# A change to a kernel

A Trainium2 kernel in Tile for eight cores. Each change is traced through the code before it is run; then its result is given, and at the end why.

## The reference

~~~python
import numpy as np
import jax
import jax.numpy as jnp
def _softmax(x, axis=-1):
    return jax.nn.softmax(x, axis=axis)
def _gelu(x):
    return jax.nn.gelu(x, approximate=True)
def _silu(x):
    return jax.nn.silu(x)
def _sigmoid(x):
    return jax.nn.sigmoid(x)
def _layernorm(x, axis=-1, eps=1e-05):
    m = jnp.mean(x, axis=axis, keepdims=True)
    v = jnp.var(x, axis=axis, keepdims=True)
    return (x - m) / jnp.sqrt(v + eps)
def _scatter_add(tgt, idx, src, axis=0):
    return tgt.at[idx].add(src)
def _segment_sum(src, seg, n):
    return jax.ops.segment_sum(src, seg, n)
kernel_name = 'mk_macaron_d1_jaxref_r4_5ff95c'
def setup_float32(seed: int=0):
    np.random.seed(seed)
    _w = jnp.asarray
    def _L0_attn_setup():
        import jax, jax.numpy as jnp
        import numpy as np
        CHUNK = 32
        key = jax.random.key(0)
        ks = jax.random.split(key, 7)
        B, T, D = (4, 2048, 256)
        s = 1.0 / np.sqrt(D)
        return {'x': jax.random.normal(ks[0], (B, T, D), jnp.float32), 'W_q': jax.random.normal(ks[1], (D, D), jnp.float32) * s, 'W_k': jax.random.normal(ks[2], (D, D), jnp.float32) * s, 'W_v': jax.random.normal(ks[3], (D, D), jnp.float32) * s, 'W_g': jax.random.normal(ks[4], (D, D), jnp.float32) * s, 'W_o': jax.random.normal(ks[5], (D, D), jnp.float32) * s, 'log_decay': jax.random.normal(ks[6], (D,), jnp.float32) * 0.1}
    _L0_attn_in = _L0_attn_setup()
    def _L0_ffn_setup():
        import jax, jax.numpy as jnp
        import numpy as np
        B, N, D = (4, 1024, 256)
        E, S, F = (16, 64, 512)
        DO = 256
        EPS = 1e-05
        def _layernorm(x, g, b):
            mu = jnp.mean(x, axis=-1, keepdims=True)
            var = jnp.mean(jnp.square(x - mu), axis=-1, keepdims=True)
            return (x - mu) * jax.lax.rsqrt(var + EPS) * g + b
        key = jax.random.key(0)
        ks = jax.random.split(key, 8)
        d = {'x': jax.random.normal(ks[0], (B, N, D), dtype=jnp.float32), 'norm_g': jnp.ones((D,), jnp.float32), 'norm_b': jnp.zeros((D,), jnp.float32), 'slot_g': jnp.ones((D,), jnp.float32), 'slot_b': jnp.zeros((D,), jnp.float32), 'scale': jnp.ones((1,), jnp.float32), 'slot_embeds': jax.random.normal(ks[1], (E, S, D), jnp.float32) / np.sqrt(D), 'Wg': jax.random.normal(ks[2], (E, D, F), jnp.float32) * np.sqrt(2.0 / (D + F)), 'bg': jnp.zeros((E, F), jnp.float32), 'Wu': jax.random.normal(ks[3], (E, D, F), jnp.float32) * np.sqrt(2.0 / (D + F)), 'bu': jnp.zeros((E, F), jnp.float32), 'Wd': jax.random.normal(ks[4], (E, F, DO), jnp.float32) * np.sqrt(2.0 / (F + DO)), 'bd': jnp.zeros((E, DO), jnp.float32)}
        return d
    _L0_ffn_in = _L0_ffn_setup()
    _d = {'L0_attn_x': _L0_attn_in['x'], 'L0_attn_W_q': _L0_attn_in['W_q'], 'L0_attn_W_k': _L0_attn_in['W_k'], 'L0_attn_W_v': _L0_attn_in['W_v'], 'L0_attn_W_g': _L0_attn_in['W_g'], 'L0_attn_W_o': _L0_attn_in['W_o'], 'L0_attn_log_decay': _L0_attn_in['log_decay'], 'L0_ffn_norm_g': _L0_ffn_in['norm_g'], 'L0_ffn_norm_b': _L0_ffn_in['norm_b'], 'L0_ffn_slot_g': _L0_ffn_in['slot_g'], 'L0_ffn_slot_b': _L0_ffn_in['slot_b'], 'L0_ffn_scale': _L0_ffn_in['scale'], 'L0_ffn_slot_embeds': _L0_ffn_in['slot_embeds'], 'L0_ffn_Wg': _L0_ffn_in['Wg'], 'L0_ffn_bg': _L0_ffn_in['bg'], 'L0_ffn_Wu': _L0_ffn_in['Wu'], 'L0_ffn_bu': _L0_ffn_in['bu'], 'L0_ffn_Wd': _L0_ffn_in['Wd'], 'L0_ffn_bd': _L0_ffn_in['bd']}
    _x0 = _d['L0_attn_x']
    _d['L0_attn_x'] = jax.random.normal(jax.random.fold_in(jax.random.key(0), 1), (4, 2048, 256), dtype=_x0.dtype)
    del _x0
    return _d
def reference_float32(L0_attn_x, L0_attn_W_q, L0_attn_W_k, L0_attn_W_v, L0_attn_W_g, L0_attn_W_o, L0_attn_log_decay, L0_ffn_norm_g, L0_ffn_norm_b, L0_ffn_slot_g, L0_ffn_slot_b, L0_ffn_scale, L0_ffn_slot_embeds, L0_ffn_Wg, L0_ffn_bg, L0_ffn_Wu, L0_ffn_bu, L0_ffn_Wd, L0_ffn_bd):
    def _L0_attn_ref(x, W_q, W_k, W_v, W_g, W_o, log_decay):
        import jax, jax.numpy as jnp
        import numpy as np
        CHUNK = 32
        B, T, D = x.shape
        C = CHUNK
        nc = T // C
        Q = x @ W_q.T
        K = x @ W_k.T
        V = x @ W_v.T
        decay = jax.lax.stop_gradient(jax.nn.sigmoid(log_decay[0]))
        pos = jnp.arange(C, dtype=x.dtype)
        diff = pos[:, None] - pos[None, :]
        mask = jnp.where(diff >= 0, decay ** diff, jnp.zeros((), x.dtype))
        Qc = Q.reshape(B, nc, C, D)
        Kc = K.reshape(B, nc, C, D)
        Vc = V.reshape(B, nc, C, D)
        S = jnp.einsum('bncd,bnkd->bnck', Qc, Kc) * mask
        O = jnp.einsum('bnck,bnkd->bncd', S, Vc).reshape(B, T, D)
        gate = jax.nn.sigmoid(x @ W_g.T)
        out = gate * O @ W_o.T + x
        return out
    def _L0_ffn_ref(x, norm_g, norm_b, slot_g, slot_b, scale, slot_embeds, Wg, bg, Wu, bu, Wd, bd):
        import jax, jax.numpy as jnp
        import numpy as np
        B, N, D = (4, 1024, 256)
        E, S, F = (16, 64, 512)
        DO = 256
        EPS = 1e-05
        def _layernorm(x, g, b):
            mu = jnp.mean(x, axis=-1, keepdims=True)
            var = jnp.mean(jnp.square(x - mu), axis=-1, keepdims=True)
            return (x - mu) * jax.lax.rsqrt(var + EPS) * g + b
        x = _layernorm(x, norm_g, norm_b)
        se = _layernorm(slot_embeds, slot_g, slot_b) * scale
        logits = jnp.einsum('bnd,esd->bnes', x, se)
        dispatch = jax.nn.softmax(logits, axis=1)
        combine = jax.nn.softmax(logits.reshape(x.shape[0], x.shape[1], -1), axis=-1)
        slots = jnp.einsum('bnd,bnes->besd', x, dispatch)
        gate = jax.nn.gelu(jnp.einsum('besd,edf->besf', slots, Wg) + bg[None, :, None, :], approximate=False)
        up = jnp.einsum('besd,edf->besf', slots, Wu) + bu[None, :, None, :]
        eout = jnp.einsum('besf,efo->beso', gate * up, Wd) + bd[None, :, None, :]
        eout = eout.reshape(eout.shape[0], -1, eout.shape[-1])
        return jnp.einsum('bns,bso->bno', combine, eout)
    x = L0_attn_x
    x = x + 0.5 * _L0_ffn_ref(_layernorm(x, axis=-1), L0_ffn_norm_g, L0_ffn_norm_b, L0_ffn_slot_g, L0_ffn_slot_b, L0_ffn_scale, L0_ffn_slot_embeds, L0_ffn_Wg, L0_ffn_bg, L0_ffn_Wu, L0_ffn_bu, L0_ffn_Wd, L0_ffn_bd)
    x = x + _L0_attn_ref(_layernorm(x, axis=-1), L0_attn_W_q, L0_attn_W_k, L0_attn_W_v, L0_attn_W_g, L0_attn_W_o, L0_attn_log_decay)
    x = x + 0.5 * _L0_ffn_ref(_layernorm(x, axis=-1), L0_ffn_norm_g, L0_ffn_norm_b, L0_ffn_slot_g, L0_ffn_slot_b, L0_ffn_scale, L0_ffn_slot_embeds, L0_ffn_Wg, L0_ffn_bg, L0_ffn_Wu, L0_ffn_bu, L0_ffn_Wd, L0_ffn_bd)
    return x
_drawn_inputs = setup_float32
def setup_float32(seed=0):
    import zlib
    import numpy as np
    out = dict(_drawn_inputs(seed))
    spreads = {'L0_ffn_norm_g': (1.0, 0.2),
     'L0_ffn_norm_b': (0.0, 0.1),
     'L0_ffn_slot_g': (1.0, 0.2),
     'L0_ffn_slot_b': (0.0, 0.1),
     'L0_ffn_bg': (0.0, 0.1),
     'L0_ffn_bu': (0.0, 0.1),
     'L0_ffn_bd': (0.0, 0.1)}
    factors = {}
    for name, (base, spread) in spreads.items():
        noise = np.random.default_rng([zlib.crc32(name.encode()), seed]).standard_normal(out[name].shape)
        drawn = base * np.exp(spread * noise) if base else spread * noise
        out[name] = jnp.asarray(drawn.astype(out[name].dtype))
    for name, factor in factors.items():
        out[name] = (out[name] * factor).astype(out[name].dtype)
    return out
def setup_inputs():
    return {k: jnp.asarray(v).astype(jnp.bfloat16) for k, v in setup_float32(0).items()}
def reference(**inputs):
    out = reference_float32(**{k: v.astype(jnp.float32) for k, v in inputs.items()})
    return jax.tree.map(lambda v: v.astype(jnp.bfloat16), out)
~~~

## The kernel

This version passes the check below. Parts that the changes do not touch are left out, as marked.

~~~python
import concourse.bass as bass
import numpy as np
from contextlib import contextmanager
import concourse.tile as tile
from concourse import mybir
from concourse.libnrt import get_dma_mask_from_physical, logical_to_physical_core_id
from concourse.libnrt import PhysicalAddress
ACT = mybir.ActivationFunctionType
OP = mybir.AluOpType
AX = mybir.AxisListType
F32 = mybir.dt.float32
BF = mybir.dt.bfloat16
ENG = mybir.EngineType
D = 256
NT = 8
EPS = 1e-5
HOP = 0.16
LOOK = 0.1
NCH = 8
def input_shard_spec():
    ab = ("core_a", "core_b")
    return {
        "L0_attn_x": (ab, "hbm", None),
        "L0_ffn_Wg": ("hbm", None, None),
        "L0_ffn_Wu": ("hbm", None, None),
        "L0_ffn_Wd": ("hbm", None, None),
        "L0_ffn_bg": ("hbm", None),
        "L0_ffn_bu": ("hbm", None),
        "L0_ffn_bd": ("hbm", None),
    }
def _peer(arm, rank):
    base = arm.logical - arm.logical % 8
    phys = logical_to_physical_core_id(base + rank, arm.node_id_4)
    pa = PhysicalAddress.from_phys(phys)
    mask = get_dma_mask_from_physical(arm.pa.phys, phys)
    return dict(pid=pa.pnc, routing_id=pa.rid, dma_engine_mask=mask)
class _Op:
    __slots__ = ("eng", "fn", "dur", "lat", "deps", "idx", "start", "end", "prio", "succ", "nb")
def _is_ap(v):
    return hasattr(v, "tensor") and hasattr(v, "ap") and hasattr(v, "offset")
# ... lines 41 to 49 left out
    idx = np.zeros(1, dtype=np.int64)
    for st, n in dims[1:]:
        idx = (idx[:, None] + st * np.arange(n)[None, :]).reshape(-1)
    idx = np.unique(idx + off) * sz // 2
    if sz == 4:
        idx = np.concatenate([idx, idx + 1])
    return ap.tensor.name, p0 // 32, (p0 + np_ - 1) // 32, idx
class _Eng:
    def __init__(self, rec, name, real):
        self._r, self._n, self._e = rec, name, real
    def __getattr__(self, m):
        real = getattr(self._e, m)
        def call(*a, **k):
            self._r.record(self._n, m, real, a, k)
        return call
class _Rec:
    def __init__(self, tc):
        nc = tc.nc
        self.tc = tc
        self.ops = []
        self.last = {}
        self._grp = None
        self.V = _Eng(self, "DVE", nc.vector)
        self.S = _Eng(self, "ACT", nc.scalar)
        self.P = _Eng(self, "POOL", nc.gpsimd)
        self.T = _Eng(self, "PE", nc.tensor)
        self.Y = _Eng(self, "SP", nc.sync)
    def _state(self, name):
        if name not in self.last:
            self.last[name] = ({}, {})
        return self.last[name]
    def _touch(self, op, ap, write):
        b = _bytes(ap)
        if b is None:
            return
        name, q0, q1, idx = b
        wr, rd = self._state(name)
        for q in range(q0, q1 + 1):
            for g in set((idx // 2).tolist()):
# ... lines 89 to 96 left out
                else:
                    rd.setdefault(key, []).append(op.idx)
    def op(self, eng, fn, reads=(), writes=(), dur=0.1, lat=0.0, nb=0):
        o = _Op()
        o.eng, o.fn, o.dur, o.lat, o.nb = eng, fn, dur, lat, nb
        o.deps, o.idx, o.succ = set(), len(self.ops), []
        self.ops.append(o)
        for r in reads:
            self._touch(o, r, False)
        for w in writes:
            self._touch(o, w, True)
        o.deps.discard(o.idx)
        return o
# ... lines 110 to 169 left out
    def group(self):
        self._grp = []
        yield
        g, self._grp = self._grp, None
        def go():
            for c in g:
                c[0]()
        self.op("PE", go, [r for c in g for r in c[1]], [w for c in g for w in c[2]],
                sum(c[3] for c in g), g[-1][4])
    @staticmethod
    def _hop(o, q):
        if o.nb:
            return 0.0
        if o.eng == q.eng:
            return 0.0 if o.eng == "PE" else 0.13
        return HOP + o.lat
    def schedule(self):
        ops = self.ops
        for o in ops:
            for d in o.deps:
                ops[d].succ.append(o.idx)
        for o in reversed(ops):
            best = 0.0
            for s in o.succ:
                t = ops[s]
                best = max(best, self._hop(o, t) + t.prio)
            if o.nb:
                best += 2.0 + o.nb / 345e3 if o.eng != "POOL" else 0.7 + o.nb / 345e3
            o.prio = o.dur + best
        free = {}
        left = [len(o.deps) for o in ops]
        avail = {}
        ready = {}
        for o in ops:
            if not left[o.idx]:
                ready.setdefault(o.eng, []).append((0.0, o.idx))
        done = 0
        order = []
        dma = 0.0
        while done < len(ops):
            best = None
            for e, lst in ready.items():
                if not lst:
                    continue
                f = free.get(e, 0.0)
                t = max(f, min(r for r, _ in lst))
                if best is None or t < best[0]:
                    best = (t, e)
            t, e = best
            lst = ready[e]
            cand = [(-ops[i].prio, i, r) for r, i in lst if r <= t + LOOK]
            _, i, r = min(cand)
            t = max(t, r)
            lst.remove((r, i))
            o = ops[i]
            o.start, o.end = t, t + o.dur
            free[e] = o.end
            fin = o.end
            if o.nb:
                dma = max(dma, o.end + 0.7) + o.nb / 345e3
                fin = dma + (0.9 if e in ("SP", "ACT") else 0.1)
            order.append(i)
            done += 1
            for s in o.succ:
                q = ops[s]
                avail[s] = max(avail.get(s, 0.0), fin + self._hop(o, q))
                left[s] -= 1
                if not left[s]:
                    ready.setdefault(q.eng, []).append((avail[s], s))
        self.est = max(o.end for o in ops)
        return order
    def run(self):
        order = self.schedule()
        E = ENG
        with self.tc.manual_schedule(engines={E.PE, E.Activation, E.DVE, E.Pool, E.SP}):
            for i in order:
                self.ops[i].fn()
def kernel(tc, ins, outs):
    with tc.sbuf_pool(name="const", bufs=1) as cp, \
         tc.psum_pool(name="ps", bufs=1) as pp:
        _body(tc, ins, outs, cp, pp)
def _body(tc, ins, outs, cp, pp):
    nc = tc.nc
    ins = {k: v[:] for k, v in ins.items()}
    out = outs[0][:]
    slsend = [cp.tile([128, 4, 130], mybir.dt.int32, name="slsend")] * 2
    slrecv = [cp.tile([128, 4, 130], mybir.dt.int32, name=f"slrecv{k}") for k in range(2)]
    eown = [cp.tile([128, 4, 256], BF, name="eown")] * 2
    erecv = [cp.tile([128, 4, 256], BF, name=f"erecv{k}") for k in range(2)]
    orecv = cp.tile([128, NCH, 7, NT // NCH, 256], BF, name="orecv")
    osend = cp.tile([128, NT, D], BF, name="sb")
    wTa = cp.tile([128, 8, 129], mybir.dt.int32, name="wTa")
# ... lines 262 to 265 left out
    ) as cc:
        R = _Rec(tc)
# ... lines 268 to 270 left out
def _main(tc, nc, R, ins, out, cp, pp, cc, sems, slsend, slrecv, eown, erecv, orecv, osend, wTa):
    V, S, P, T, Y = R.V, R.S, R.P, R.T, R.Y
    rots = {}
    def rot(name, shape, dt, n):
        if name not in rots:
            rots[name] = [[cp.tile(shape, dt, name=f"{name}{k}") for k in range(n)], 0]
        r = rots[name]
        r[1] += 1
        return r[0][(r[1] - 1) % n]
    def const(name, shape, dt):
        return cp.tile(shape, dt, name=name)
    ps = pp.tile([128, 8, 512], F32, name="ps")
    def bank(b, lo=0, hi=512):
        return ps[:, b, lo:hi]
    def bank2(b):
        return ps[:, b:b + 2, :].rearrange("p b c -> p (b c)")
    def bankh(b, lo=0, hi=1024):
        return ps[:, b, :].bitcast(BF)[:, lo:hi]
    qn = {}
    def quarter(b):
        q = qn.get(b, 0)
        qn[b] = q + 1
        return bankh(b, (q % 4) * 256, (q % 4) * 256 + 256)
    def swap(dst, src, sem):
        box = {}
        def send():
            for arm in tc.SwitchCoreId([ENG.Pool], n=128):
                rank = arm.logical % 8
                to = _peer(arm, rank ^ 1)
                cc.remote_dma(dst, src, remote_sem=sem, **to)
                box["inc"] = bin(to["dma_engine_mask"]).count("1")
        def wait():
            cc.wait_inc(sem, box["inc"], acquire=[dst])
        s = R.op("POOL", send, [src], [], 0.5, 0.0, src.nbytes())
        w = R.op("POOL", wait, [src], [dst], 0.05)
        w.deps.add(s.idx)
        return s
    xb = const("xb", [128, NT, D], BF)
    xv = ins["L0_attn_x"].flatten_outer_dims().rearrange("(i p) d -> p i d", p=128)
    for lo, hi in ((0, 2), (2, 5), (5, 8)):
        Y.dma_start(xb[:, lo:hi, :], xv[:, lo:hi, :])
    rows = const("rows", [128, 4, D], BF)
    scl = const("scl", [128, 1], BF)
    S.dma_start(scl[:], ins["L0_ffn_scale"].unsqueeze(0).broadcast_to([128, 1]))
    for k, nm in ((0, "slot_g"), (2, "norm_g"), (3, "norm_b"), (1, "slot_b")):
        S.dma_start(rows[:, k, :], ins["L0_ffn_" + nm].unsqueeze(0).broadcast_to([128, D]))
    sb = osend
    sev = ins["L0_ffn_slot_embeds"].flatten_outer_dims()
    def load_se():
        pid = nc.sync.partition_id()
        own = nc.sync.snap(pid * 128)
        nc.sync.dma_start(sb[:, 0, :], sev[bass.ds(own, 128), :])
    R.op("SP", load_se, [], [sb[:, 0]], 1.5, 0.0, 65536)
    ldt = const("ldt", [128, 1], BF)
    Y.dma_start(ldt[:], ins["L0_attn_log_decay"][0:1].unsqueeze(0).broadcast_to([128, 1]))
    gbr = const("gbr", [4, 128], BF)
    for q, nm in enumerate(["norm_g", "norm_b"]):
        Y.dma_start(gbr[2 * q:2 * q + 2, :], ins["L0_ffn_" + nm].rearrange("(k p) -> k p", p=128))
    bdt = const("bdt", [128, 4, D], BF)
    bdv = ins["L0_ffn_bd"].rearrange("(j e) d -> e j d", e=2)
    for e in range(2):
        Y.dma_start(bdt[64 * e:64 * e + 64], bdv[e:e + 1].broadcast_to([64, 4, D]))
    bgu = const("bgu", [128, 2, 4, 128], BF)
    P.memset(bgu[:], 0.0)
    wat = {}
    for nm in ["W_q", "W_k", "W_v", "W_g", "W_o"]:
        wat[nm] = const("n" + nm, [128, 2, D], BF)
        Y.dma_start(wat[nm][:], ins["L0_attn_" + nm].rearrange("(k p) d -> p k d", p=128))
    for q, nm in enumerate(["bg", "bu"]):
        Y.dma_start(bgu[0:8, q], ins["L0_ffn_" + nm].rearrange("(j e) (f p) -> (e f) j p", e=2, p=128))
    wg = const("wg", [128, 8, 2, 512], BF)
    wu = const("wu", [128, 8, 2, 512], BF)
    wd = const("wd", [128, 4, 4, 2, 256], BF)
    ident = const("ident", [128, 128], BF)
    def mk_ident():
        g = nc.gpsimd
        g.memset(ident[:], 1.0)
        g.affine_select(out=ident[:], in_=ident[:], compare_op=OP.is_equal, fill=0.0, base=0,
                        pattern=[[-1, 128]], channel_multiplier=1)
    R.op("POOL", mk_ident, [], [ident[:]], 0.5)
    mhalf = const("mhalf", [128, NT], F32)
    P.memset(mhalf[:], -0.5)
    xh = const("xh", [128, NT, 258], BF)
    P.memset(xh[:, :, 128:129], 1.0)
    P.memset(xh[:, :, 257:258], 0.0)
    sel = const("sel", [128, 512], BF)
    def mk_sel():
        g = nc.gpsimd
        g.memset(sel[:], 1.0)
        g.affine_select(out=sel[:], in_=sel[:], compare_op=OP.is_ge, fill=0.0, base=0,
                        pattern=[[1, 512]], channel_multiplier=-64)
        g.affine_select(out=sel[:], in_=sel[:], compare_op=OP.is_ge, fill=0.0, base=63,
                        pattern=[[-1, 512]], channel_multiplier=64)
    R.op("POOL", mk_sel, [], [sel[:]], 2.0)
    def stats(srcs, a, b):
        k = len(srcs)
        st = rot("bn", [128, 4, 6], F32, 8)
        mv = rot("mv", [128, 4, 2], F32, 8)
        r = rot("r", [128, 4], F32, 8)
        t = rot("rst", [128, 4], F32, 8)
        for q, s_ in enumerate(srcs):
            V.bn_stats(st[:, q, :], s_)
            V.bn_aggr(mv[:, q, :], st[:, q, :])
        P.tensor_scalar(t[:, 0:k], mv[:, 0:k, 1], a, b, op0=OP.mult, op1=OP.add)
        P.tensor_tensor(r[:, 0:k], t[:, 0:k], mhalf[:, 0:k], op=OP.pow)
        return mv, r
    sclf = const("sclf", [128, 1], F32)
    V.tensor_copy(sclf[:], scl[:])
    GN = const("GN", [128, D], F32)
    GB = const("GB", [128, D], F32)
    BN = const("BN", [128, 258], F32)
    tb = rot("lc", [128, 1024], BF, 2)[:, 0:512].bitcast(F32)
    sg = const("sg", [128, 4], F32)
    Dm = [const(f"Dm{k}", [128, NT, 512], BF) for k in range(2)]
    P.memset(BN[:, 128:129], 0.0)
    V.scalar_tensor_tensor(GN[:], in0=rows[:, 0, :], scalar=sclf[:], in1=rows[:, 2, :],
                           op0=OP.mult, op1=OP.mult)
    V.scalar_tensor_tensor(GB[:], in0=rows[:, 0, :], scalar=sclf[:], in1=rows[:, 3, :],
                           op0=OP.mult, op1=OP.mult)
    V.tensor_reduce(sg[:, 0:1], GB[:], axis=AX.X, op=OP.add)
    V.tensor_scalar(sg[:, 1:2], sg[:, 0:1], -1.0, None, op0=OP.mult)
    V.scalar_tensor_tensor(tb[:, 0:256], in0=rows[:, 1, :], scalar=sclf[:], in1=rows[:, 3, :],
                           op0=OP.mult, op1=OP.mult)
    V.tensor_reduce(sg[:, 2:3], tb[:, 0:256], axis=AX.X, op=OP.add)
    V.scalar_tensor_tensor(tb[:, 0:256], in0=rows[:, 1, :], scalar=sclf[:], in1=rows[:, 2, :],
                           op0=OP.mult, op1=OP.mult)
    V.tensor_scalar(BN[:, 0:128], tb[:, 0:128], tb[:, 255:256], None, op0=OP.subtract)
    V.tensor_scalar(BN[:, 129:257], tb[:, 128:256], tb[:, 255:256], None, op0=OP.subtract)
    wD = const("wD", [128, 2, 512], BF)
    wm = const("wm", [128, 129], mybir.dt.int32)
    jk = const("jk", [128, D], BF)
    def wr(h, k):
        return wTa[:, 4 * h:4 * h + 4, k * 64:(k + 1) * 64].bitcast(BF)
    def cv(h):
        return wTa[:, 4 * h:4 * h + 4, 128:129].bitcast(F32)[:, :, 0]
    def se_tile(mv, r):
        se = sb[:, 0, :]
        u = Dm[0][:, 0, :].bitcast(F32)
        t = Dm[1][:].rearrange("p a b -> p (a b)")[:, 0:516].bitcast(F32)
        sm = const("sm", [128, 4], F32)
        V.scalar_tensor_tensor(u, in0=se, scalar=mv[:, 0, 0:1], in1=GN[:],
                               op0=OP.subtract, op1=OP.mult)
        V.scalar_tensor_tensor(sm[:, 1:2], in0=u[:, 255:256], scalar=-1.0, in1=r[:, 0:1],
                               op0=OP.mult, op1=OP.mult)
        V.tensor_tensor_reduce(out=jk[:], in0=se, in1=GB[:], scale=1.0, scalar=0.0,
                               op0=OP.mult, op1=OP.add, accum_out=sm[:, 0:1])
        V.scalar_tensor_tensor(sm[:, 2:3], in0=mv[:, 0, 0:1], scalar=sg[:, 1:2], in1=sm[:, 0:1],
                               op0=OP.mult, op1=OP.add)
        V.tensor_scalar(t[:, 128:129], sm[:, 2:3], r[:, 0:1], sg[:, 2:3], op0=OP.mult, op1=OP.add)
        V.tensor_copy(wm[:, 128:129].bitcast(F32), t[:, 128:129])
        S.activation(t.rearrange("p (a b) -> p a b", b=129)[:, :, 0:128],
                     u.rearrange("p (a b) -> p a b", b=128), ACT.Identity,
                     scale=r[:, 0:1], bias=sm[:, 1:2])
        wl = const("wl", [128, D], BF)
        V.tensor_tensor(wl[:], t[:, 0:256], BN[:, 0:256], op=OP.add)
        pt = quarter(7)
        for k in range(2):
            T.transpose(pt[:, k * 128:(k + 1) * 128], wl[:, k * 128:(k + 1) * 128], ident[:])
        S.copy(wm[:, 0:128].bitcast(BF), pt)
    def spread():
        def place(t, rank):
            return (4 if rank % 2 == t // 4 else 0) + t % 4
        box = set()
        def send():
            for arm in tc.SwitchCoreId([ENG.Pool], n=128):
                rank = arm.logical % 8
                tot = 0
                for x in (1, 2, 3, 4, 5, 6, 7):
                    to = _peer(arm, rank ^ x)
                    cc.remote_dma(wTa[:, place(rank, rank ^ x)], wm[:], remote_sem=sems[6], **to)
                    src = logical_to_physical_core_id(arm.logical - rank + (rank ^ x), arm.node_id_4)
                    tot += bin(get_dma_mask_from_physical(src, arm.pa.phys)).count("1")
                box.add(tot)
                me = place(rank, rank)
                nc.gpsimd.tensor_copy(wTa[:, me, 0:128].bitcast(BF), wm[:, 0:128].bitcast(BF))
                nc.gpsimd.tensor_copy(wTa[:, me, 128:129].bitcast(F32), wm[:, 128:129].bitcast(F32))
            assert len(box) == 1, box
        def wait():
            cc.wait_inc(sems[6], min(box), acquire=[wTa[:]])
        s_ = R.op("POOL", send, [wm[:]], [], 2.5, 0.0, 66048 * 7)
        w = R.op("POOL", wait, [wm[:]], [wTa[:]], 0.5)
        w.deps.add(s_.idx)
        return s_
    x1 = const("x1", [128, NT, D], F32)
    xT = const("xT", [128, NT, 2, 128], BF)
    CT = const("CT", [128, NT, 8, 128], BF)
# ... lines 457 to 460 left out
    def ffn_in(i, src, mv, r, q, pt, lb, ct_copy):
        V.tensor_scalar(
            xh[:, i, :].rearrange("p (a b) -> p a b", b=129)[:, :, 0:128],
            src.rearrange("p (a b) -> p a b", b=128),
            mv[:, q, 0:1], r[:, q:q + 1], op0=OP.subtract, op1=OP.mult)
        for k in range(2):
            T.transpose(pt[:, k * 128:(k + 1) * 128], xh[:, i, k * 128:(k + 1) * 128], ident[:])
        S.copy(xT[:, i].rearrange("p k s -> p (k s)"), pt)
        L = bank2(lb)
        for h in range(2):
            with R.group():
                for k in range(2):
                    T.matmul(L[:, h * 512:(h + 1) * 512].rearrange("p (a b) -> p a b", b=128),
                             lhsT=xT[:, i, k, :], rhs=wr(h, k), start=(k == 0), stop=(k == 1))
        lc = run if i == 0 else rot("lc", [128, 1024], BF, 2)
        V.tensor_scalar(lc[:], L, -1.0, None, op0=OP.mult, op1=OP.min,
                        accum_out=negm[:, i:i + 1])
        C = rot("C", [128, 1024], BF, 3)
        S.activation(C[:], L, ACT.Exp, bias=negm[:, i:i + 1], accum_out=csum[:, i:i + 1])
        if i:
            V.tensor_tensor(run[:], run[:], lc[:], op=OP.min)
        dst = CT[:, i].rearrange("p t n -> p (t n)")
        for ct, lo, n, copies in ct_copy:
            for st in range(lo, lo + n):
                T.transpose(ct[:, (st - lo) * 128:(st - lo + 1) * 128],
                            C[:, st * 128:(st + 1) * 128], ident[:])
            for eng, a, b in copies:
                eng(dst[:, a:b], ct[:, a - lo * 128:b - lo * 128])
    dum = const("dum", [128, 2], F32)
    def ffn_mid(f):
        rr = rot("rr", [128, NT], F32, 2)
        rB = rot("rB", [128, NT], BF, 2)
        rS = rot("rS", [128, NT], F32, 2)
        for h in range(2):
            pt = bankh(4, h * 512, h * 512 + 512)
            hs = slice(4 * h, 4 * h + 4)
            for q in range(4):
                st = 4 * h + q
                T.transpose(pt[:, q * 128:(q + 1) * 128], run[:, st * 128:(st + 1) * 128], ident[:])
            V.tensor_reduce(rS[:, hs], pt.rearrange("p (t n) -> p t n", t=4), axis=AX.X, op=OP.min)
            V.tensor_tensor(rB[:, hs], rS[:, hs], cv(h), op=OP.add)
            for q in range(4):
                T.matmul(ps[0:1, 5, q * 128:(q + 1) * 128] if h == 0 else ps[0:1, 6, q * 128:(q + 1) * 128],
                         lhsT=rB[:, 4 * h + q:4 * h + q + 1], rhs=ident[:], start=True, stop=True)
            (V.tensor_copy if h == 0 else S.copy)(wD[0:1, h, :], ps[0:1, 5 + h, :])
        V.tensor_copy(rr[:], rB[:])
        nd = 0
        for h in range(2):
            for g in range(4):
                L = bank2((0, 2, 6)[nd % 3])
                nd += 1
                for q in range(2):
                    i = 2 * g + q
                    with R.group():
                        T.matmul(L[:, q * 512:(q + 1) * 512].rearrange("p (a b) -> p a b", b=128),
                                 lhsT=xT[:, i, 0, :], rhs=wr(h, 0), start=True, stop=False)
                        T.matmul(L[:, q * 512:(q + 1) * 512], lhsT=xT[:, i, 1, :],
                                 rhs=wD[:, h, :], start=False, stop=True)
                S.activation(Dm[h][:, 2 * g:2 * g + 2, :].rearrange("p q s -> p (q s)"), L, ACT.Exp)
            if h == 0:
                for j in range(4):
                    acc = bank(4 + j % 2)
                    with R.group():
                        for i in range(NT):
                            T.matmul(acc[:, 0:257], lhsT=Dm[0][:, i, j * 128:(j + 1) * 128],
                                     rhs=xh[:, i, 0:257], start=(i == 0), stop=(i == NT - 1))
                    V.tensor_copy(slsend[f][:, j, 0:128].bitcast(BF).rearrange("p (a b) -> p a b", b=128),
# ... lines 528 to 606 left out
    def combine(f, i, b, split):
        acc = bank(b, 0, 256)
        def part(sts):
            with R.group():
                for st in sts:
                    src = eown[f] if st >= 4 else erecv[f]
                    T.matmul(acc, lhsT=CT[:, i, st, :], rhs=src[:, st % 4, :],
                             start=(st == 4), stop=(st == 3))
        if split:
            part((4, 5, 6))
            part((7,))
            part((0, 1, 2))
            part((3,))
        else:
            part((4, 5, 6, 7, 0, 1, 2, 3))
        return acc
    se_tile(*stats([sb[:, 0, :]], 1.0, EPS))
    xch = spread()
    P.memset(wg[:, 0, 0, 0:1], 0.0)
    R.ops[-1].deps.add(xch.idx)
    wgv = ins["L0_ffn_Wg"].rearrange("e (k p) f -> p e k f", p=128)
    wuv = ins["L0_ffn_Wu"].rearrange("e (k p) f -> p e k f", p=128)
    first_w = len(R.ops)
    for e in range(8):
        Y.dma_start(wg[:, e], wgv[:, e])
        Y.dma_start(wu[:, e], wuv[:, e])
        Y.dma_start(wd[:, e // 2, :, e % 2, :],
                    ins["L0_ffn_Wd"][e].rearrange("(f p) o -> p f o", p=128))
    for n_, o in enumerate(R.ops[first_w:]):
        if n_:
            o.deps.add(first_w + n_ - 1)
    xs = []
    for g in range(4):
        xs.append(stats([xb[:, 2 * g + q, :] for q in range(2)], 1.0 + EPS, EPS * EPS))
    for h in range(2):
        P.tensor_copy(wD[:, h, :].rearrange("p (a b) -> p a b", b=128), wr(h, 1))
    for i in range(NT):
        mv, r = xs[i // 2]
        ffn_in(i, xb[:, i, :], mv, r, i % 2, quarter(4), 2 * (i % 2),
               [(bankh(5 + i % 2), 0, 8, [(S.copy, 0, 768), (V.tensor_copy, 768, 1024)])])
    gbf = const("gbf", [128, 4], F32)
    pt = quarter(7)
    T.transpose(pt[:, 0:4], gbr[:], ident[0:4, 0:4])
    V.tensor_copy(gbf[:], pt[:, 0:4])
    Am = const("Am", [128, 2, D], BF)
    for it in range(2):
        pa = bank(7, it * 256, it * 256 + 256)
        with R.group():
            for o in range(2):
                T.matmul(pa, lhsT=wat["W_q"][:, o, it * 128:(it + 1) * 128],
                         rhs=wat["W_k"][:, o, :], start=(o == 0), stop=(o == 1))
        S.copy(Am[:, it, :], pa)
    wTt = {}
    for n_, nm in enumerate(["W_v", "W_g", "W_o"]):
        wTt[nm] = const("t" + nm, [128, 2, D], BF)
        pt = bankh(7, (n_ % 2) * 512, (n_ % 2) * 512 + 512)
        for it in range(2):
            for o in range(2):
                T.transpose(pt[:, it * 256 + o * 128:it * 256 + (o + 1) * 128],
                            wat[nm][:, o, it * 128:(it + 1) * 128], ident[:])
        S.copy(wTt[nm][:].rearrange("p k d -> p (k d)"), pt)
    mask = const("mask", [128, 4, 32], F32)
    dif = const("dif", [128, 32], F32)
    dec = const("dec", [128, 1], F32)
    dps = const("dps", [128, 32], F32)
    pw = const("pw", [128, 32], F32)
    P.memset(mask[:], 0.0)
    def mk_dif():
        for b in range(4):
            nc.gpsimd.iota(dif[32 * b:32 * b + 32, :], pattern=[[1, 32]], base=0,
                           channel_multiplier=-1, allow_small_or_imprecise_dtypes=True)
    R.op("POOL", mk_dif, [], [dif[:]], 0.6)
    S.activation(dec[:], ldt[:], ACT.Tanh, scale=0.5)
    V.tensor_scalar(dec[:], dec[:], 0.5, 0.5, op0=OP.mult, op1=OP.add)
    V.tensor_scalar(dps[:], dif[:], 0.0, None, op0=OP.max)
    V.tensor_scalar(dif[:], dif[:], 0.0, 0.5, op0=OP.is_ge, op1=OP.mult)
    P.tensor_tensor(pw[:], dec[:].broadcast_to([128, 32]), dps[:], op=OP.pow)
    R.ops[-1].deps.update(o.idx for o in R.ops[xch.idx:-1] if o.eng == "PE")
    P.tensor_tensor(pw[:], pw[:], dif[:], op=OP.mult)
    for b in range(4):
        P.tensor_copy(mask[32 * b:32 * b + 32, b, :], pw[32 * b:32 * b + 32, :])
    ffn_mid(0)
    def first(i, b, split):
        acc = combine(0, i, b, split)
        V.scalar_tensor_tensor(x1[:, i, :], in0=acc, scalar=crec[:, i:i + 1],
                               in1=xb[:, i, :], op0=OP.mult, op1=OP.add)
    def attn_tile(i):
        if i >= 5:
            first(i, 4, False)
        mv, r = stats([x1[:, i, :]], 1.0, EPS)
        y = rot("y", [128, D], BF, 3)
        V.tensor_scalar(y[:], x1[:, i, :], mv[:, 0, 0:1], r[:, 0:1],
                        op0=OP.subtract, op1=OP.mult)
        P.tensor_tensor(x1[:, i, :], x1[:, i, :], y[:], op=OP.add)
        pt = bankh(6, 512, 768)
        for k in range(2):
# ... lines 703 to 728 left out
        S.copy(vb[:], pv[:, 0:256])
        sT = rot("sTa", [128, 128], BF, 3)
        V.tensor_tensor(sT[:], po[:, 0:128], mask[:].rearrange("p a b -> p (a b)"), op=OP.mult)
        for k in range(2):
            T.matmul(po[:, k * 128:(k + 1) * 128], lhsT=vb[:, k * 128:(k + 1) * 128],
                     rhs=sT[:], start=True, stop=True)
        go = rot("go", [128, 2, 128], BF, 3)
        V.scalar_tensor_tensor(go[:].rearrange("p k s -> p (k s)"), in0=th[:], scalar=1.0,
                               in1=po[:, 0:256], op0=OP.add, op1=OP.mult)
        with R.group():
            for k in range(2):
                T.matmul(po[:, 256:512], lhsT=go[:, k, :], rhs=wTt["W_o"][:, k, :],
                         start=(k == 0), stop=(k == 1))
        V.tensor_tensor(x1[:, i, :], x1[:, i, :], po[:, 256:512], op=OP.add)
        mv2, r2 = stats([x1[:, i, :]], 1.0 + EPS, EPS * EPS)
        ffn_in(i, x1[:, i, :], mv2, r2, 0, bankh(6, 768, 1024), 2 * (i % 2),
               [(bankh(4, 512, 1024), 4 * h, 4, [(S.copy, 512 * h, 512 * h + 512)]) for h in range(2)])
    for i in range(5):
        first(i, (4, 0, 1, 2, 3)[i], True)
    for i in range(NT):
        attn_tile(i)
    ffn_mid(1)
    TPC = NT // NCH
    ov = out.flatten_outer_dims().rearrange("(r i p) d -> p r i d", r=8, i=NT, p=128)
    def gather(c):
        lo, hi = c * TPC, (c + 1) * TPC
# ... lines 755 to 773 left out
    order = const("order", [128, 1], F32)
    LAG = 2
# ... lines 776 to 784 left out
~~~

## The check

Each version is built for the chip and then run in the instruction-level simulator with its race detector on. The run must end, and the outputs must be finite and agree with the reference within bounds. A version can fail by a data race, a semaphore race, a deadlock, NaN or inf, wrong values, a read of memory that it has not written, or a refusal by the build. The simulator fills memory that was never written with NaN and refuses most reads of bytes that still belong to an earlier tile. Tile gives a tile its slot at its first write; tiles of one tag take their slots in the order in which the code first writes them, while other ready work may be reordered; a deadlock over slots is found when the kernel is built.

## Change 1, to the kernel above

~~~diff
--- before.py
+++ after.py
@@ -21,6 +21,7 @@
     ab = ("core_a", "core_b")
     return {
         "L0_attn_x": (ab, "hbm", None),
+        "L0_ffn_slot_embeds": (("core_a", "core_b", "hbm"), None, None),
         "L0_ffn_Wg": ("hbm", None, None),
         "L0_ffn_Wu": ("hbm", None, None),
         "L0_ffn_Wd": ("hbm", None, None),
@@ -69,6 +70,7 @@
         self.ops = []
         self.last = {}
         self._grp = None
+        self.fills = []
         self.V = _Eng(self, "DVE", nc.vector)
         self.S = _Eng(self, "ACT", nc.scalar)
         self.P = _Eng(self, "POOL", nc.gpsimd)
@@ -186,6 +188,7 @@
     def schedule(self):
         ops = self.ops
         for o in ops:
+            o.end = None
             for d in o.deps:
                 ops[d].succ.append(o.idx)
         for o in reversed(ops):
@@ -222,6 +225,14 @@
             t = max(t, r)
             lst.remove((r, i))
             o = ops[i]
+            if e == "PE":
+                for first, stop, fn in self.fills:
+                    if any(ops[x].end is None for x in first) or ops[stop].end is not None:
+                        continue
+                    c = max([free.get(e, 0.0)] + [ops[x].end + 0.3 for x in first])
+                    while c + 0.5 < t:
+                        order.append(fn)
+                        c += 0.16
             o.start, o.end = t, t + o.dur
             free[e] = o.end
             fin = o.end
@@ -243,7 +254,7 @@
         E = ENG
         with self.tc.manual_schedule(engines={E.PE, E.Activation, E.DVE, E.Pool, E.SP}):
             for i in order:
-                self.ops[i].fn()
+                (i if callable(i) else self.ops[i].fn)()
 def kernel(tc, ins, outs):
     with tc.sbuf_pool(name="const", bufs=1) as cp, \
          tc.psum_pool(name="ps", bufs=1) as pp:
@@ -307,20 +318,15 @@
         return s
     xb = const("xb", [128, NT, D], BF)
     xv = ins["L0_attn_x"].flatten_outer_dims().rearrange("(i p) d -> p i d", p=128)
+    sb = osend
+    Y.dma_start(sb[:, 0, :], ins["L0_ffn_slot_embeds"].flatten_outer_dims())
     for lo, hi in ((0, 2), (2, 5), (5, 8)):
         Y.dma_start(xb[:, lo:hi, :], xv[:, lo:hi, :])
     rows = const("rows", [128, 4, D], BF)
     scl = const("scl", [128, 1], BF)
+    for k, nm in ((2, "norm_g"), (0, "slot_g"), (1, "slot_b"), (3, "norm_b")):
+        S.dma_start(rows[:, k, :], ins["L0_ffn_" + nm].unsqueeze(0).broadcast_to([128, D]))
     S.dma_start(scl[:], ins["L0_ffn_scale"].unsqueeze(0).broadcast_to([128, 1]))
-    for k, nm in ((0, "slot_g"), (2, "norm_g"), (3, "norm_b"), (1, "slot_b")):
-        S.dma_start(rows[:, k, :], ins["L0_ffn_" + nm].unsqueeze(0).broadcast_to([128, D]))
-    sb = osend
-    sev = ins["L0_ffn_slot_embeds"].flatten_outer_dims()
-    def load_se():
-        pid = nc.sync.partition_id()
-        own = nc.sync.snap(pid * 128)
-        nc.sync.dma_start(sb[:, 0, :], sev[bass.ds(own, 128), :])
-    R.op("SP", load_se, [], [sb[:, 0]], 1.5, 0.0, 65536)
     ldt = const("ldt", [128, 1], BF)
     Y.dma_start(ldt[:], ins["L0_attn_log_decay"][0:1].unsqueeze(0).broadcast_to([128, 1]))
     gbr = const("gbr", [4, 128], BF)
@@ -331,13 +337,10 @@
     for e in range(2):
         Y.dma_start(bdt[64 * e:64 * e + 64], bdv[e:e + 1].broadcast_to([64, 4, D]))
     bgu = const("bgu", [128, 2, 4, 128], BF)
-    P.memset(bgu[:], 0.0)
     wat = {}
     for nm in ["W_q", "W_k", "W_v", "W_g", "W_o"]:
         wat[nm] = const("n" + nm, [128, 2, D], BF)
         Y.dma_start(wat[nm][:], ins["L0_attn_" + nm].rearrange("(k p) d -> p k d", p=128))
-    for q, nm in enumerate(["bg", "bu"]):
-        Y.dma_start(bgu[0:8, q], ins["L0_ffn_" + nm].rearrange("(j e) (f p) -> (e f) j p", e=2, p=128))
     wg = const("wg", [128, 8, 2, 512], BF)
     wu = const("wu", [128, 8, 2, 512], BF)
     wd = const("wd", [128, 4, 4, 2, 256], BF)
@@ -361,7 +364,6 @@
                         pattern=[[1, 512]], channel_multiplier=-64)
         g.affine_select(out=sel[:], in_=sel[:], compare_op=OP.is_ge, fill=0.0, base=63,
                         pattern=[[-1, 512]], channel_multiplier=64)
-    R.op("POOL", mk_sel, [], [sel[:]], 2.0)
     def stats(srcs, a, b):
         k = len(srcs)
         st = rot("bn", [128, 4, 6], F32, 8)
@@ -375,54 +377,40 @@
         P.tensor_tensor(r[:, 0:k], t[:, 0:k], mhalf[:, 0:k], op=OP.pow)
         return mv, r
     sclf = const("sclf", [128, 1], F32)
-    V.tensor_copy(sclf[:], scl[:])
     GN = const("GN", [128, D], F32)
     GB = const("GB", [128, D], F32)
-    BN = const("BN", [128, 258], F32)
-    tb = rot("lc", [128, 1024], BF, 2)[:, 0:512].bitcast(F32)
-    sg = const("sg", [128, 4], F32)
+    BN = const("BN", [128, D], F32)
+    sg = const("sg", [128, 8], F32)
+    jk = const("jk", [128, D], BF)
     Dm = [const(f"Dm{k}", [128, NT, 512], BF) for k in range(2)]
-    P.memset(BN[:, 128:129], 0.0)
-    V.scalar_tensor_tensor(GN[:], in0=rows[:, 0, :], scalar=sclf[:], in1=rows[:, 2, :],
-                           op0=OP.mult, op1=OP.mult)
-    V.scalar_tensor_tensor(GB[:], in0=rows[:, 0, :], scalar=sclf[:], in1=rows[:, 3, :],
-                           op0=OP.mult, op1=OP.mult)
-    V.tensor_reduce(sg[:, 0:1], GB[:], axis=AX.X, op=OP.add)
-    V.tensor_scalar(sg[:, 1:2], sg[:, 0:1], -1.0, None, op0=OP.mult)
-    V.scalar_tensor_tensor(tb[:, 0:256], in0=rows[:, 1, :], scalar=sclf[:], in1=rows[:, 3, :],
-                           op0=OP.mult, op1=OP.mult)
-    V.tensor_reduce(sg[:, 2:3], tb[:, 0:256], axis=AX.X, op=OP.add)
-    V.scalar_tensor_tensor(tb[:, 0:256], in0=rows[:, 1, :], scalar=sclf[:], in1=rows[:, 2, :],
-                           op0=OP.mult, op1=OP.mult)
-    V.tensor_scalar(BN[:, 0:128], tb[:, 0:128], tb[:, 255:256], None, op0=OP.subtract)
-    V.tensor_scalar(BN[:, 129:257], tb[:, 128:256], tb[:, 255:256], None, op0=OP.subtract)
     wD = const("wD", [128, 2, 512], BF)
     wm = const("wm", [128, 129], mybir.dt.int32)
-    jk = const("jk", [128, D], BF)
     def wr(h, k):
         return wTa[:, 4 * h:4 * h + 4, k * 64:(k + 1) * 64].bitcast(BF)
     def cv(h):
         return wTa[:, 4 * h:4 * h + 4, 128:129].bitcast(F32)[:, :, 0]
-    def se_tile(mv, r):
+    def se_tile():
         se = sb[:, 0, :]
         u = Dm[0][:, 0, :].bitcast(F32)
-        t = Dm[1][:].rearrange("p a b -> p (a b)")[:, 0:516].bitcast(F32)
-        sm = const("sm", [128, 4], F32)
+        mv, r = stats([se], 1.0, EPS)
+        V.tensor_tensor(GN[:], rows[:, 0, :], rows[:, 2, :], op=OP.mult)
         V.scalar_tensor_tensor(u, in0=se, scalar=mv[:, 0, 0:1], in1=GN[:],
                                op0=OP.subtract, op1=OP.mult)
-        V.scalar_tensor_tensor(sm[:, 1:2], in0=u[:, 255:256], scalar=-1.0, in1=r[:, 0:1],
-                               op0=OP.mult, op1=OP.mult)
+        V.tensor_tensor(BN[:], rows[:, 1, :], rows[:, 2, :], op=OP.mult)
+        V.tensor_copy(sclf[:], scl[:])
+        V.scalar_tensor_tensor(GN[:], in0=u, scalar=r[:, 0:1], in1=BN[:], op0=OP.mult, op1=OP.add)
+        wl = const("wl", [128, D], BF)
+        V.tensor_scalar(wl[:], GN[:], GN[:, 255:256], sclf[:], op0=OP.subtract, op1=OP.mult)
+        V.tensor_tensor_reduce(out=GB[:], in0=rows[:, 0, :], in1=rows[:, 3, :], scale=1.0, scalar=0.0,
+                               op0=OP.mult, op1=OP.add, accum_out=sg[:, 0:1])
         V.tensor_tensor_reduce(out=jk[:], in0=se, in1=GB[:], scale=1.0, scalar=0.0,
-                               op0=OP.mult, op1=OP.add, accum_out=sm[:, 0:1])
-        V.scalar_tensor_tensor(sm[:, 2:3], in0=mv[:, 0, 0:1], scalar=sg[:, 1:2], in1=sm[:, 0:1],
-                               op0=OP.mult, op1=OP.add)
-        V.tensor_scalar(t[:, 128:129], sm[:, 2:3], r[:, 0:1], sg[:, 2:3], op0=OP.mult, op1=OP.add)
-        V.tensor_copy(wm[:, 128:129].bitcast(F32), t[:, 128:129])
-        S.activation(t.rearrange("p (a b) -> p a b", b=129)[:, :, 0:128],
-                     u.rearrange("p (a b) -> p a b", b=128), ACT.Identity,
-                     scale=r[:, 0:1], bias=sm[:, 1:2])
-        wl = const("wl", [128, D], BF)
-        V.tensor_tensor(wl[:], t[:, 0:256], BN[:, 0:256], op=OP.add)
+                               op0=OP.mult, op1=OP.add, accum_out=sg[:, 1:2])
+        V.tensor_tensor_reduce(out=jk[:], in0=rows[:, 1, :], in1=rows[:, 3, :], scale=1.0, scalar=0.0,
+                               op0=OP.mult, op1=OP.add, accum_out=sg[:, 2:3])
+        S.activation(sg[:, 3:4], sg[:, 0:1], ACT.Copy, scale=-1.0)
+        S.activation(sg[:, 4:5], mv[:, 0, 0:1], ACT.Identity, scale=sg[:, 3:4], bias=sg[:, 1:2])
+        S.activation(sg[:, 5:6], sg[:, 4:5], ACT.Identity, scale=r[:, 0:1], bias=sg[:, 2:3])
+        S.activation(wm[:, 128:129].bitcast(F32), sg[:, 5:6], ACT.Copy, scale=sclf[:])
         pt = quarter(7)
         for k in range(2):
             T.transpose(pt[:, k * 128:(k + 1) * 128], wl[:, k * 128:(k + 1) * 128], ident[:])
@@ -467,6 +455,7 @@
             T.transpose(pt[:, k * 128:(k + 1) * 128], xh[:, i, k * 128:(k + 1) * 128], ident[:])
         S.copy(xT[:, i].rearrange("p k s -> p (k s)"), pt)
         L = bank2(lb)
+        mark.setdefault("L", len(R.ops))
         for h in range(2):
             with R.group():
                 for k in range(2):
@@ -487,6 +476,10 @@
             for eng, a, b in copies:
                 eng(dst[:, a:b], ct[:, a - lo * 128:b - lo * 128])
     dum = const("dum", [128, 2], F32)
+    mark = {}
+    def warm(b):
+        return lambda: nc.tensor.matmul(bank(b, 0, 256), lhsT=ident[:], rhs=xb[:, 0, :],
+                                        start=True, stop=True)
     def ffn_mid(f):
         rr = rot("rr", [128, NT], F32, 2)
         rB = rot("rB", [128, NT], BF, 2)
@@ -509,6 +502,8 @@
             for g in range(4):
                 L = bank2((0, 2, 6)[nd % 3])
                 nd += 1
+                if nd == 3:
+                    R.fills.append((mark["free7"], len(R.ops), warm(7)))
                 for q in range(2):
                     i = 2 * g + q
                     with R.group():
@@ -620,8 +615,16 @@
         else:
             part((4, 5, 6, 7, 0, 1, 2, 3))
         return acc
-    se_tile(*stats([sb[:, 0, :]], 1.0, EPS))
+    se_tile()
     xch = spread()
+    def after_xch():
+        R.ops[-1].deps.add(xch.idx)
+    P.memset(bgu[:], 0.0)
+    after_xch()
+    for q, nm in enumerate(["bg", "bu"]):
+        Y.dma_start(bgu[0:8, q], ins["L0_ffn_" + nm].rearrange("(j e) (f p) -> (e f) j p", e=2, p=128))
+    R.op("POOL", mk_sel, [], [sel[:]], 1.6)
+    after_xch()
     P.memset(wg[:, 0, 0, 0:1], 0.0)
     R.ops[-1].deps.add(xch.idx)
     wgv = ins["L0_ffn_Wg"].rearrange("e (k p) f -> p e k f", p=128)
@@ -647,7 +650,9 @@
     gbf = const("gbf", [128, 4], F32)
     pt = quarter(7)
     T.transpose(pt[:, 0:4], gbr[:], ident[0:4, 0:4])
+    after_xch()
     V.tensor_copy(gbf[:], pt[:, 0:4])
+    gbf_op = R.ops[-1].idx
     Am = const("Am", [128, 2, D], BF)
     for it in range(2):
         pa = bank(7, it * 256, it * 256 + 256)
@@ -655,6 +660,7 @@
             for o in range(2):
                 T.matmul(pa, lhsT=wat["W_q"][:, o, it * 128:(it + 1) * 128],
                          rhs=wat["W_k"][:, o, :], start=(o == 0), stop=(o == 1))
+        after_xch()
         S.copy(Am[:, it, :], pa)
     wTt = {}
     for n_, nm in enumerate(["W_v", "W_g", "W_o"]):
@@ -664,7 +670,9 @@
             for o in range(2):
                 T.transpose(pt[:, it * 256 + o * 128:it * 256 + (o + 1) * 128],
                             wat[nm][:, o, it * 128:(it + 1) * 128], ident[:])
+                after_xch()
         S.copy(wTt[nm][:].rearrange("p k d -> p (k d)"), pt)
+    wo_op = R.ops[-1].idx
     mask = const("mask", [128, 4, 32], F32)
     dif = const("dif", [128, 32], F32)
     dec = const("dec", [128, 1], F32)
@@ -676,6 +684,7 @@
             nc.gpsimd.iota(dif[32 * b:32 * b + 32, :], pattern=[[1, 32]], base=0,
                            channel_multiplier=-1, allow_small_or_imprecise_dtypes=True)
     R.op("POOL", mk_dif, [], [dif[:]], 0.6)
+    after_xch()
     S.activation(dec[:], ldt[:], ACT.Tanh, scale=0.5)
     V.tensor_scalar(dec[:], dec[:], 0.5, 0.5, op0=OP.mult, op1=OP.add)
     V.tensor_scalar(dps[:], dif[:], 0.0, None, op0=OP.max)
@@ -685,6 +694,8 @@
     P.tensor_tensor(pw[:], pw[:], dif[:], op=OP.mult)
     for b in range(4):
         P.tensor_copy(mask[32 * b:32 * b + 32, b, :], pw[32 * b:32 * b + 32, :])
+    R.fills.append(([xch.idx], mark["L"], warm(6)))
+    mark["free7"] = [gbf_op, wo_op]
     ffn_mid(0)
     def first(i, b, split):
         acc = combine(0, i, b, split)
@@ -740,6 +751,7 @@
                 T.matmul(po[:, 256:512], lhsT=go[:, k, :], rhs=wTt["W_o"][:, k, :],
                          start=(k == 0), stop=(k == 1))
         V.tensor_tensor(x1[:, i, :], x1[:, i, :], po[:, 256:512], op=OP.add)
+        mark["free7"] = [R.ops[-1].idx]
         mv2, r2 = stats([x1[:, i, :]], 1.0 + EPS, EPS * EPS)
         ffn_in(i, x1[:, i, :], mv2, r2, 0, bankh(6, 768, 1024), 2 * (i % 2),
                [(bankh(4, 512, 1024), 4 * h, 4, [(S.copy, 512 * h, 512 * h + 512)]) for h in range(2)])
~~~

### Trace

1. The hunks in order.
 - Shard spec: `L0_ffn_slot_embeds` is split on dim 0 by three axes.
 - `_Rec`: a `fills` list. `schedule` sets `o.end = None` and may append callables when PE idles; `run` calls them.
 - Loads: `sb[:, 0, :]` is loaded by a plain SP DMA; the `rows` loads are reordered.
 - `bgu` memset, its DMAs and `mk_sel` move behind `xch`.
 - `BN` shrinks from 258 to 256 columns, `sg` grows to 8, and `tb` and `sm` go.
 - `se_tile` is rewritten: `GN`, `BN`, `wl`, `GB`, `sg[:, 0:6]`, `wm`.
 - `ffn_in` and `attn_tile` record `mark`; `warm(b)` writes PSUM bank 6 or 7.
 - `after_xch()` is added to setup work on bank 7 and to `mk_dif`.

2. Does the new shard hold the same rows? The full shape is [16, 64, 256]. Eight shards give [2, 64, 256], which flattens to [128, 256] and fits `sb[:, 0, :]`. The old start was `pid * 128`, so pid 0 took experts 0-1, pid 3 took 6-7, and pid 7 took 14-15. The x input uses (core_a, core_b) on the batch and hbm on the sequence half, and the output uses `(r i p)`, so rank is 4a+2b+h. The tuple order core_a, core_b, hbm gives that same index. Rows agree.

3. Are the moved pieces written before use? `bgu` is memset and then filled by DMA into partitions 0:8, recorded in that order. `mk_sel` is recorded before `ffn_mid(0)`. `after_xch()` adds a dependency on an earlier index, so no cycle arises. After a `with R.group()` it stands outside the block, where `self.op("PE", ...)` has just appended the grouped op. `mark = {}` is executed before any `ffn_in` call.

4. Fill on bank 6. `R.fills.append(([xch.idx], mark["L"], warm(6)))` is open from the send until the first logits group. It reads `ident`, which the `se_tile` transposes already needed, and `xb[:, 0, :]`, an early load. Tile 0 uses banks 4, 0-1 and 5. Tile 1 writes `bankh(6)` only after its own logits and exp. Both tiles' logits wait for the same `wTa`, and their `xb` load and statistics are shared, so tile 0 is expected to go first. No live data in bank 6 is evident in that window.

5. Fill on bank 7. `gbf_op` and `wo_op` must have ended. W_v and W_o use half 0, while W_g uses half 1, so `wo_op` does not by itself imply that the W_g copy is done; that rests on priorities. The stop op is the q = 0 group of `bank2(6)`, writing bank 6, whereas q = 1 writes bank 7. The q = 0 group also waits for the `S.copy` out of `ps[0:1, 6, :]`; q = 1 does not. Could q = 1 be placed first, followed by a PE gap above 0.5, so that `warm(7)` destroys it before Exp? The text permits it, but it depends on the estimated times. In equal readiness the tie falls to the smaller index, q = 0. This stays a possible fault, with finite wrong data as its result. The bank use in `attn_tile` is partly left out, so the second window is not settled.

6. Operand legality in `se_tile`. The two pointer scalars of `V.tensor_scalar(wl[:], GN[:], GN[:, 255:256], sclf[:], ...)` are both F32 and so share a dtype, which the Trainium skill's page on DVE scalar operands requires. `accum_out` targets are F32. `sclf` is written before the op. Activation scales and biases are [128,1] F32, a form that the ScalarE page allows. All SBUF inputs start at partition 0.

7. The algebra of the values. Rows are 0 = slot_g, 1 = slot_b, 2 = norm_g, 3 = norm_b.
 - `u = (se - m) * slot_g * norm_g`, then `GN = u * r + slot_b * norm_g`, then `wl = (GN - GN[255]) * scale`. As a 256-vector this is w[c] minus w[255], the right weights.
 - `sg[4] = -m * sum(slot_g norm_b) + sum(se slot_g norm_b)`; `sg[5]` multiplies by r and adds `sum(slot_b norm_b)`; `wm[:, 128]` scales it. The constant c is right.

8. Is the column placement of `wl` still what the consumer expects? The removed code built a 258-wide `t` in blocks of 129:
 - `t[0:128]` held the `u` part of w[0..127];
 - `t[128]` held c, with `P.memset(BN[:, 128:129], 0.0)` keeping it;
 - `t[129:257]` held the `u` part of w[128..255].
 Then `wl = t[:, 0:256] + BN[:, 0:256]` gave [w0..w127, c, w128..w254]. Dropping w255 was free, because it had been made zero.
 The new `wl` is [w0..w127, w128, ..., w255], with no slot for c.

9. Did the other operand change to match? `xh` is untouched: `P.memset(xh[:, :, 128:129], 1.0)`, and `ffn_in` writes through `rearrange("p (a b) -> p a b", b=129)[:, :, 0:128]`. Columns 0:128 hold x0..x127, column 128 holds 1, and columns 129:257 hold x128..x255. The k = 1 transpose reads `xh[:, i, 128:256]` = [1, x128, ..., x254].
 Contraction rows for k = 1 are now:
 - row 0: 1 times w128, where c is wanted;
 - row 1: x128 times w129, where w128 is wanted;
 - row 64: x191 times w192, where w191 is wanted;
 - row 127: x254 times w255 = 0, where w254 is wanted.
 Half of the contraction is shifted by one column.

10. Could a later stage restore it? `spread` sends `wm` whole, `wr(h, 1)` returns columns 64:128 of the words unchanged, and `wD` is a copy of `wr(h, 1)`. `ffn_mid` overwrites `wD[0:1, h, :]` with the reduced minimum plus `cv(h)`, which confirms that row 0 is the constant's row. That fixes neither rows 1..127 nor the combine logits, which use `wr(h, 1)` directly.

11. Size of the damage. Layer-normalised x and slot rows have entries near 1, so a logit's spread is about 16, and half of its terms now pair unrelated columns. Both softmaxes are sharp, so dispatch chooses other tokens and combine other slots. Is an overflow possible? Combine subtracts its own row maximum. Dispatch gets L - w128 + c - max(L), so its exponent is at most c - w128, a few units. Values stay finite. All 8 tiles, both FFN passes and all cores are hit.

12. Weighing. The `wl` layout fault is certain on every schedule; the bank 7 window only depends on scheduling and would also give finite wrong data. No build, race or deadlock fault was traced. The forecast is finite outputs far from the reference, from `wl` having lost the 129-column layout that `xh` still uses.

Verdict before the run: it gives wrong values (chance of passing: 3 in 100).

### Result

The version gave wrong values.

~~~text
AssertionError: relative error 4.465505e-01 > 2e-2
assert 0.4465504517219064 < 0.02
~~~

## Trying a fix

Steps 8 to 10 found it: relative error 0.4465505 against 2e-2 comes from `wl` holding w128 to w255 in columns 128 to 255, while `xh` pairs column 128 with 1. A repair must put c in column 128 and w128 to w254 in columns 129 to 255.

~~~diff
--- before.py
+++ after.py
@@ -401,5 +401,8 @@
         V.scalar_tensor_tensor(GN[:], in0=u, scalar=r[:, 0:1], in1=BN[:], op0=OP.mult, op1=OP.add)
         wl = const("wl", [128, D], BF)
-        V.tensor_scalar(wl[:], GN[:], GN[:, 255:256], sclf[:], op0=OP.subtract, op1=OP.mult)
+        V.tensor_scalar(wl[:, 0:128], GN[:, 0:128], GN[:, 255:256], sclf[:],
+                        op0=OP.subtract, op1=OP.mult)
+        V.tensor_scalar(wl[:, 129:256], GN[:, 128:255], GN[:, 255:256], sclf[:],
+                        op0=OP.subtract, op1=OP.mult)
         V.tensor_tensor_reduce(out=GB[:], in0=rows[:, 0, :], in1=rows[:, 3, :], scale=1.0, scalar=0.0,
                                op0=OP.mult, op1=OP.add, accum_out=sg[:, 0:1])
@@ -411,4 +414,5 @@
         S.activation(sg[:, 4:5], mv[:, 0, 0:1], ACT.Identity, scale=sg[:, 3:4], bias=sg[:, 1:2])
         S.activation(sg[:, 5:6], sg[:, 4:5], ACT.Identity, scale=r[:, 0:1], bias=sg[:, 2:3])
+        S.activation(wl[:, 128:129], sg[:, 5:6], ACT.Copy, scale=sclf[:])
         S.activation(wm[:, 128:129].bitcast(F32), sg[:, 5:6], ACT.Copy, scale=sclf[:])
         pt = quarter(7)
~~~

The three writes cover all 256 columns of `wl` once and restore the order that `xh` pairs with; combine again gets c from row 0 and dispatch keeps `cv(h)`. They are recorded before the transposes and need no new tile. The new activation repeats a form that already built. What remains is the bank 7 fill of step 5, which a shifted schedule could place over a live q = 1 result; that needs an unusual order, so a pass is expected. Chance of passing: 88 in 100.

The patched version passed the check.

The pass confirms that the column layout of `wl` was the whole of what the check objected to in this version. The patch cures the fault and keeps the rewritten `se_tile`, the shard and the fills; it splits one Vector write in two and adds one activation. It was not run on a chip. The stop op of the bank 7 fill, open to doubt since step 5, is unchanged, and one passing schedule does not prove it.

## Why change 1 failed

The rule that decides is the code's own: both operands of a contraction need the same row order. Before the change, the blocks of 129 in `t` and in `xh` kept the two alike, and the addition of `BN`, with column 128 set to 0.0, left c in its slot.

A chip would be harmed too: the code gives it the same wrong products.

The trace in hindsight. Step 9 decided it, pairing the new `wl` of step 8 with the unchanged `xh`; step 10 ruled out a later correction. The recount of rows 0, 1, 64 and 127 in step 9 holds.

The pass of the patched version shows that the new shard, the moved loads and the fills met no objection in that schedule. The bank 7 doubt of step 5 remains as code, because the patch does not touch `R.fills`. Steps 4 and 5 leaned on estimated times, and the second window on left-out lines of `attn_tile`. Step 3's claims about the moved pieces agree with the pass.

To carry over. When a change rebuilds one matmul operand that carries an inserted constant column, write out its columns beside those of the other operand, index by index, and check that both still hold that slot in the same place.
